# A change to a kernel

A Trainium2 kernel in raw Bass. Each change is traced through the code before it is run; then its result is given, and at the end why.

## The inputs

The reference program's inputs, by name, type and shape:

~~~text
L0_attn_z: float32 [4, 1024, 256]
L0_attn_ln_scale: float32 [256]
L0_attn_ln_bias: float32 [256]
L0_attn_w_qkv: float32 [256, 768]
L0_attn_w_proj: float32 [256, 256]
L0_attn_b_proj: float32 [256]
L0_ffn_index_b: int32 [512]
L0_ffn_index_t: int32 [512]
L0_ffn_sw1: float32 [128, 256]
L0_ffn_sb1: float32 [128]
L0_ffn_sw2: float32 [128, 256]
L0_ffn_sb2: float32 [128]
L0_ffn_sw3: float32 [256, 128]
L0_ffn_sb3: float32 [256]
L0_ffn_s_ln_g: float32 [128]
L0_ffn_s_ln_b: float32 [128]
L0_ffn_sg_w: float32 [1, 256]
L0_ffn_sg_b: float32 [1]
L0_ffn_eg_w: float32 [8, 256]
L0_ffn_eg_b: float32 [8]
L0_ffn_exp_bias: float32 [8]
L0_ffn_ew1: float32 [8, 128, 256]
L0_ffn_eb1: float32 [8, 128]
L0_ffn_ew2: float32 [8, 128, 256]
L0_ffn_eb2: float32 [8, 128]
L0_ffn_ew3: float32 [8, 256, 128]
L0_ffn_eb3: float32 [8, 256]
L0_ffn_sel_ln_g: float32 [128]
L0_ffn_sel_ln_b: float32 [128]
~~~

## The kernel

This version passes the check below. Parts that the changes do not touch are left out, as marked.

~~~python
import struct
from contextlib import ExitStack
import concourse.bass as bass
from concourse import mybir
P = 128
B, N, D = 4, 1024, 256
H, HD = 16, 16
E, F = 8, 128
M = 512
NT = N // P
KD = D // P
EPS = 1e-5
GH = 4
G = H // GH
HALF = 512
NH = N // HALF
HU = G * NH
QT = HALF // P
KR = 3 * HD
KS = HD - 2
KM = KR + KS + 2
VS = HD + 1
VW = 32
MT = M // P
PRODUCTS = [(0, 0), (1, 0), (0, 1), (1, 1)]
STACK = [(par, HD if r < 3 else KS, 64 * par + r * HD, k, q) for r, (k, q) in enumerate(PRODUCTS) for par in range(2)]
TOP = 2.0 ** 13
MAX_ROW = 2.0 ** 15
ONES = struct.unpack("<f", struct.pack("<HH", 0x3F80, 0x3F80))[0]
SL = HU * NT
NS = B * SL
LEAD = 12
SLOTS = NS + LEAD + 3
QK_LEAD = (4, 5, 6, 7)
QK_AT = (1, 2, 4, 5)
Z_AT = ((17, 19, 21, 23), (9, 11, 13, 15))
V_AT = (26, 28, 51, 53)
P_AT = (17, 19, 22, 24)
QK_NEXT_AT = (33, 35, 37, 39)
X_AT = (41, 42, 43, 44)
H_AT = (45, 46, 48, 49)
U_AT = (57, 58)
W_AT = (59, 60, 61, 62)
MT_AT = (2, 9, 17, 25, 33, 41, 49, 57)
Z_STATS = ((9, 10), (1, 2))
Y_STATS = (19, 22, 24, 26)
X_STATS = (33, 35)
U_STATS = (51, 53)
F_AT = ((4, 5), (0, 1))
D_AT = (43, 51, 14, 20)
ROWS = 16 * (1 + GH)
def ring_order():
    at = {-1: [("z", 0, i) for i in (0, 2, 1, 3)] + [("qk", 0, c, h) for c in range(2) for h in range(NH)]
          + [("v", 0, i) for i in range(4)]}
    for t in range(SLOTS):
        w, tau = divmod(t, SL)
        e = t - LEAD
        fill = []
        def add(ok, at, *keys):
            fill.extend(key for key, slot in zip(keys, at) if ok and slot == tau)
        add(1 <= w < B, QK_AT, *(("qk", w, c, h) for c in (2, 3) for h in range(NH)))
        add(w + 1 < B, Z_AT[w > 0], *(("z", w + 1, i) for i in range(4)))
        add(1 <= w < B, P_AT, *(("p", w - 1, i) for i in range(4)))
        add(w + 1 < B, V_AT, *(("v", w + 1, i) for i in range(4)))
        add(w + 1 < B, QK_NEXT_AT, *(("qk", w + 1, c, h) for c in range(2) for h in range(NH)))
        add(1 <= w < B, X_AT, *(("x", w - 1, i) for i in range(4)))
        add(1 <= w < B, H_AT, *(("h", w - 1, i) for i in range(4)))
        add(1 <= w < B, U_AT, *(("u", w - 1, i) for i in range(2)))
        add(1 <= w < B, W_AT, *(("w", w - 1, i) for i in range(4)))
        mt = [("mt", t // 8 - 1)] if tau in MT_AT and 0 <= t // 8 - 1 < B * HU else []
        pairs = [[("max", t, j) for j in js] if t < NS else [] for js in ((0, 1), (2, 3))]
        at[t] = mt + fill + pairs[0] + pairs[1] if e >= 0 else pairs[0] + mt + fill + pairs[1]
    last = B - 1
    at[SLOTS] = ([("p", last, i) for i in range(4)]
                 + [("x", last, 0), ("x", last, 2), ("h", last, 0), ("h", last, 1), ("x", last, 1), ("x", last, 3)]
                 + [("h", last, 2), ("h", last, 3), ("gate",), ("mh", 0), ("mh", 1), ("oh",), ("te", 0), ("tg",)]
                 + [("mw", i) for i in range(2)] + [("u", last, i) for i in range(2)] + [("te", 1)]
                 + [("w", last, i) for i in range(4)])
    return at
RING_AT = ring_order()
RING = [item for t in range(-1, SLOTS + 1) for item in RING_AT[t]]
R_INDEX = {item: i for i, item in enumerate(RING)}
BY_ACT = ("z", "qk", "v", "x", "u", "te", "tg")
ADDED = ("p", "h", "w")
def by_act(key):
    return key[0] in BY_ACT or key[0] in ADDED and key[1] < B - 1
TAKEN = {}
for _item in RING:
    _who = by_act(_item)
    TAKEN[_item] = (_who, sum(1 for k in TAKEN if TAKEN[k][0] == _who))
X_LOADS = [("pre", 0), ("pre", 1), ("pre", 2), ("post", 0), ("pre", 3), ("post", 1), ("post", 2), ("post", 3)]
def slots_of(tau, at):
    return [i for i, slot in enumerate(at) if slot == tau]
def max_item(t, j):
    p = (t % 8) * 2 + j // 2
    return p // (2 * QT) * 2 + j % 2, p // 2 % QT, p % 2
def max_column(t, j):
    h, qt, kh = max_item(t, j)
    return ((h % 2 * 2 + h // 2) * QT + qt) * 2 + kh
def build(nc, x, ln_params, w_q, w_k, w_v, w_proj, b_proj, index_b, index_t, sw12, sb12, sw3, sb3,
          hidden_ln, gate_w, gate_b, exp_bias, ew12, ebias12, ew3, eb3, out):
    f32, bf16, f16, i32, u32 = mybir.dt.float32, mybir.dt.bfloat16, mybir.dt.float16, mybir.dt.int32, mybir.dt.uint32
    ALU, ACT, AX = mybir.AluOpType, mybir.ActivationFunctionType, mybir.AxisListType
    x1_dram = nc.dram_tensor("x1_scratch", [B * N, D], f32, kind="Internal").ap()
    over_dram = nc.dram_tensor("reciprocal_scratch", [B * HU, GH * HALF], f32, kind="Internal").ap()
# ... lines 106 to 109 left out
    with ExitStack() as ctx:
        def sb(name, shape, dt=f32):
            return ctx.enter_context(nc.sbuf_tensor(name, shape, dt))
        def sem(name):
            return ctx.enter_context(nc.semaphore(name))
# ... lines 115 to 131 left out
        prob = sb("prob", [P, 2, GH, HALF])
        oT = sb("oT", [P, 2, HALF])
        wq = sb("wq", [P, KD, D])
        wk = sb("wk", [P, KD, D])
# ... lines 136 to 159 left out
        LN = ["z", "y", "x", "u", "f", "m", "g", "e", "o"]
# ... lines 161 to 200 left out
        sbuf2 = [ctx.enter_context(nc.psum_tensor(f"sc{i}", [P, 2 * HALF], f32)) for i in range(2)]
        ring = [ctx.enter_context(nc.psum_tensor(f"ring{i}", [P, HALF], f32)) for i in range(3)]
        obank = ctx.enter_context(nc.psum_tensor("obank", [P, HALF], f32))
# ... lines 204 to 248 left out
        s_av = sem("value_product_step")
        s_oT = sem("output_evacuated")
        s_total = [sem("sums_spread_first_half"), sem("sums_spread_second_half")]
        s_over = [sem("reciprocals_stored_first_half"), sem("reciprocals_stored_second_half")]
        s_rows = [sem("result_rows_first_half"), sem("result_rows_second_half")]
# ... lines 254 to 290 left out
        def expert_bank(i):
            return sbuf2[1][:, i * HALF:(i + 1) * HALF].rearrange("p (t d) -> p t d", t=2)
        def routing(e):
            return sbuf2[0][:, e % 2 * HALF:(e % 2 + 1) * HALF]
# ... lines 295 to 314 left out
        C_FIRST = 16 * len(first_loads)
        C_ALL = 16 * len(const_loads)
        PACK = [16 * len(STACK), 16 * len(STACK) * NH]
        LARGEST = [item for item in STACK if item[1] == HD]
        REST = [item for item in STACK if item[1] < HD]
        K0 = Q0 = 16 * len(LARGEST)
        def packed(a, k):
            return PACK[a] * k - (Q0 if a == 1 else K0)
        def x_count(kind, b):
            return 16 * (X_LOADS.index((kind, b)) + 1)
        @block.sync
        def _(sp):
            def load_x(b):
                sp.dma_start(x_sb[:, :, :], x_tiles[b, :, :, :]).then_inc(s_xin, 16)
            def pack_step(b, c, i):
                for n in range(2 * i, 2 * i + 2):
                    if n in (0, len(STACK)):
                        sp.wait_ge(s_second, 2 * KD * b + c + (n > 0) + 1)
                        if b > 0:
                            sp.wait_ge(s_av, SL * (b - 1) + (SL // 2 if c < 2 else SL))
                    par, dims, row, k, q = STACK[n if n < len(STACK) else (n - len(STACK)) // NH]
                    rows, h0, src = slice(row, row + dims), c // 2 * 4, slice(par * 64, par * 64 + dims * 4)
# ... lines 337 to 342 left out
            def result_rows(u):
                b, g, qh = u // HU, u % HU // NH, u % NH
                row, cols = GH * HD * (g % 2), slice(qh * HALF, (qh + 1) * HALF)
                sp.wait_ge(s_oT, u + 1)
                if u >= NH:
                    sp.wait_ge(s_recip, u - 1)
                sp.dma_start(total[:, qh, :], oT[HD:P:VW, qh, :]).then_inc(s_total[qh], 16)
                if u % HU == 0 and b > 0:
                    sp.wait_ge(r_full, R_INDEX["p", b - 1, 3] + 1)
                for i in range(GH):
                    sp.dma_start(yA[row + i * HD:row + (i + 1) * HD, g // 2, cols],
                                 oT[i * VW:i * VW + HD, qh, :]).then_inc(s_rows[qh], 16)
            def reciprocals_out(u):
                sp.wait_ge(s_recip, u + 1)
                sp.dma_start(over_dram[u, :].rearrange("(p n) -> p n", p=P), over[:, u % NH, :]).then_inc(s_over[u % NH], 16)
            def reciprocals_in(u):
                b, g, qh = u // HU, u % HU // NH, u % NH
                n = 4 * b + 2 * (g // 2) + qh
                row = GH * HD * (g % 2)
                sp.wait_ge(s_over[qh], 16 * (u // NH + 1))
                if g % 2 == 0 and n >= 2:
                    sp.wait_ge(s_div, n - 1)
                sp.dma_start(sums[row:row + GH * HD, qh, :],
                             over_dram[u, :].rearrange("(i o n) -> i o n", i=GH, o=1).to_broadcast([GH, HD, HALF]))\
                  .then_inc(s_rows[qh], 16)
            sp.dma_start(x_sb[:, 0:4, :], x_tiles[0, :, 0:4, :]).then_inc(s_xhalf, 16)
            sp.dma_start(x_sb[:, 4:8, :], x_tiles[0, :, 4:8, :]).then_inc(s_xin, 16)
# ... lines 370 to 408 left out
            for t in range(SLOTS):
                w, tau = divmod(t, SL)
                if tau in MT_AT and 0 <= t // 8 - 1 < B * HU:
                    u = t // 8 - 1
                    g, qh = u % HU // NH, u % NH
                    sp.wait_ge(rv_free, TAKEN["mt", u][1] + 1)
                    first = g * GH // 2
                    for par in range(2):
                        for j in range(2):
                            row = 64 * par + KM - 2 + j
                            sp.dma_start(qp[row:row + 1, qh, first:first + 2, :],
                                         mp[GH // 2 * QT * par:GH // 2 * QT * (par + 1), u % 2, j, :])\
                              .then_inc(s_mrow[u % 2], 16)
                for u in range(B * HU):
                    first = 8 * u + 8 + LEAD + (4 if u % HU == 0 else 1)
                    if t == first and u < B * HU - 1:
                        result_rows(u)
                    if t == first + 3 and u < B * HU - 1:
                        reciprocals_out(u)
                    if t == first + 4 and u < B * HU - 1:
                        reciprocals_in(u)
                if w < B and 12 <= tau < 24:
                    pack_step(w, 2, tau - 12)
                if w + 1 < B and 46 <= tau < 58:
                    pack_step(w + 1, 0, tau - 46)
                if 1 <= w < B and tau == 11:
                    if w + 1 < B:
                        sp.wait_ge(s_norm["z"], w + 2)
                    else:
                        sp.wait_ge(s_x1, w - 1)
                    load_x(w - 1)
# ... lines 440 to 460 left out
            last = B - 1
            sp.wait_ge(s_av, NS)
            sp.dma_start(we12, ew12.rearrange("(k p) e f -> p k e f", p=P)).then_inc(s_we, 16)
            sp.dma_start(we3, ew3).then_inc(s_we, 16)
# ... lines 465 to 473 left out
        def _(pool):
# ... lines 475 to 477 left out
            pool.wait_ge(s_iota, 1)
            nc.gpsimd.affine_select(out=ident[:, :], in_=ident[:, :], compare_op=ALU.not_equal, fill=1.0,
                                    base=0, pattern=[[-1, P]], channel_multiplier=1).then_inc(s_made, 1)
            nc.gpsimd.memset(vaug[:, :, :, :], 0.0).then_inc(s_small, 1)
# ... lines 482 to 487 left out
            def step(ins):
                nonlocal steps
                ins.then_inc(s_pool, 1)
                steps += 1
                pool.wait_ge(s_pool, steps)
            def rstd_of(k, n, t0, T, a):
                pool.wait_ge(s_mean[k], n + 1)
                step(nc.gpsimd.tensor_scalar(lv[k][:, t0:t0 + T], mv[k][:, t0:t0 + T, 1], 1.0, EPS, ALU.mult, ALU.add))
                nc.gpsimd.tensor_tensor(rstd[k][:, a, t0:t0 + T], lv[k][:, t0:t0 + T], mhalf[:, 0:T], ALU.pow)\
                    .then_inc(s_rstd[k], 1)
            def mean_of(k, n, a, width):
                half = st6[k == "z"]
                mean0, sq0, mean1, sq1 = half[:, :, 1], half[:, :, 2], half[:, :, 4], half[:, :, 5]
                pool.wait_ge(s_stats[k], n + 1)
                nc.gpsimd.tensor_tensor(sum_m[:, :], mean0, mean1, ALU.add)
                nc.gpsimd.tensor_tensor(dif_m[:, :], mean0, mean1, ALU.subtract)
                step(nc.gpsimd.tensor_tensor(sum_q[:, :], sq0, sq1, ALU.add))
                nc.gpsimd.tensor_scalar(neg[k][:, a, :], sum_m[:, :], -0.5, 0.0, ALU.mult, ALU.add)
                nc.gpsimd.tensor_scalar(sum_q[:, :], sum_q[:, :], 1.0 / width, 0.0, ALU.mult, ALU.add)
                step(nc.gpsimd.tensor_tensor(dif_q[:, :], dif_m[:, :], dif_m[:, :], ALU.mult))
                step(nc.gpsimd.tensor_scalar(dif_q[:, :], dif_q[:, :], 0.25, 0.0, ALU.mult, ALU.add))
                nc.gpsimd.tensor_tensor(mv[k][:, :, 1], sum_q[:, :], dif_q[:, :], ALU.add).then_inc(s_mean[k], 1)
            def neg_of(k, a):
                step(nc.gpsimd.tensor_scalar(neg[k][:, a, :], mv[k][:, :, 0], -1.0, 0.0, ALU.mult, ALU.add))
            def scaled(dst, src, k, a, scale, width):
                for t in range(NT):
                    ins = nc.gpsimd.tensor_scalar(dst[:, t, 0:width], src[:, t, 0:width], neg[k][:, a, t:t + 1],
                                                  scale[:, t:t + 1], ALU.add, ALU.mult)
                return ins
# ... lines 517 to 530 left out
            def z_with_bias(b):
                a = b
                pool.wait_ge(s_xin, x_count("post", b))
                if b > 0:
                    pool.wait_ge(s_res, b)
                    pool.wait_ge(s_x1st, 16 * b)
                scaled(x1, x_sb, "z", a, rstd["z"][:, a, :], D).then_inc(s_zs, 1)
                pool.wait_ge(s_zs, b + 1)
                nc.gpsimd.tensor_tensor(x1[:, :, :], x1[:, :, :],
                                        bproj[:, :].rearrange("p (o d) -> p o d", o=1).to_broadcast([P, NT, D]),
                                        ALU.add).then_inc(s_zb, 1)
            def add(kind, b, i):
                pool.wait_ge(ra_free, TAKEN[kind, b, i][1] + 1)
                if kind == "p" and i == 0:
                    pool.wait_ge(s_zb, b + 1)
                t = slice(2 * i, 2 * i + 2)
                if kind == "p":
                    nc.gpsimd.tensor_tensor(x1[:, t, :], x1[:, t, :], zn[:, t, :], ALU.add).then_inc(s_added[kind], 1)
                else:
                    nc.gpsimd.tensor_tensor(hid[:, t, :], hid[:, t, :], {"h": b12, "w": b3}[kind][:, :]
                                            .rearrange("p (o d) -> p o d", o=1).to_broadcast([P, 2, D]),
                                            ALU.add).then_inc(s_added[kind], 1)
            def over_sums(b, kk, qh):
                u = HU * b + (2 * kk + 1) * NH + qh
                cols = slice(qh * HALF, (qh + 1) * HALF)
                pool.wait_ge(s_rows[qh], ROWS * (u // NH + 1))
                nc.gpsimd.tensor_tensor(yA[:, kk, cols], yA[:, kk, cols], sums[:, qh, :], ALU.mult).then_inc(s_div, 1)
            def second_part(b, c):
                n = 2 * KD * b + c
                pool.wait_ge(s_part, 2 * n + 2)
                nc.gpsimd.tensor_tensor(parts[:, c % 2, 1, :], qkf[:, :], parts[:, c % 2, 0, :], ALU.subtract)\
                    .then_inc(s_second, 1)
            def scatter(i):
                for c in range(2 * i, 2 * i + 2):
                    nc.gpsimd.indirect_dma_start(out_rows,
                                                 bass.IndirectOffsetOnAxis(ap=idx[:, c:c + 1].bitcast(u32), axis=0),
                                                 mhid[:, c, :], None).then_inc(s_scat, 16)
# ... lines 568 to 670 left out
        def _(sc):
            def take_r(*key):
                sc.wait_ge(r_full, R_INDEX[key] + 1)
                return ring[R_INDEX[key] % 3]
            def evac_T(dst, key, i, scale=1.0, bias=0.0):
                kk, h = i // NH, i % NH
                src = take_r(*key)
                nc.scalar.activation(dst[:, kk, h * HALF:(h + 1) * HALF], src[:, :], ACT.Identity, scale=scale,
                                     bias=bias).then_inc(ra_free, 1)
            def ring_item(key):
                kind, b = key[0], key[1]
                if kind == "z":
                    i = key[2]
                    if i == 0 and b == 1:
                        sc.wait_ge(s_lead, 4)
                    elif i == 0 and b > 1:
                        sc.wait_ge(r_full, R_INDEX["qk", b - 1, 3, 1] + 1)
                    evac_T(zT, key, i, lnp[:, 0, i // NH:i // NH + 1], lnp[:, 1, i // NH:i // NH + 1])
                elif kind == "qk":
                    c, h = key[2], key[3]
                    n = 2 * KD * b + c
                    half = slice(h * HALF, (h + 1) * HALF)
                    i = NH * (c - 2) + h
                    if n >= 2 and b == 0:
                        sc.wait_ge(s_lead, i + 1)
                        src, taken, count = sbuf2[i // 2][:, i % 2 * HALF:(i % 2 + 1) * HALF], s_leadfree, i + 1
                    else:
                        src, taken, count = take_r(*key), ra_free, TAKEN[key][1] + 1
                    if h == 0 and n == 0:
                        sc.wait_ge(s_scale, 1)
                    if h == 0 and n >= 1:
                        sc.wait_ge(s_second, n)
                    if h == 0 and n >= 2:
                        sc.wait_ge(s_pack[c % 2], packed(c % 2, n // 2))
                        if n == 2:
                            sc.wait_ge(s_k0, K0)
                        if n == 3:
                            sc.wait_ge(s_q0, Q0)
                    nc.scalar.activation(qkf[:, half], src[:, :], ACT.Identity, scale=scale[:, c % 2:c % 2 + 1]).then_inc(taken, 1)
                    sc.wait_ge(taken, count)
                    nc.scalar.activation(parts[:, c % 2, 0, half], qkf[:, half], ACT.Copy).then_inc(s_part, 1)
                elif kind == "v":
                    i = key[2]
                    src = take_r(*key)
                    if i == 0 and b >= 2:
                        sc.wait_ge(s_av, SL * (b - 1))
                    if i == 0 and b == 0:
                        sc.wait_ge(s_vset, 1)
                    nc.scalar.activation(
                        vaug[:, b % 2, 2 * i:2 * i + 2, 0:VS * H].rearrange("p t (h c) -> p t h c", c=VS)[:, :, :, 0:HD],
                        src[:, :].rearrange("p (t h d) -> p t h d", t=2, h=H), ACT.Copy).then_inc(ra_free, 1)
                elif kind == "x":
                    evac_T(yT, key, key[2])
                elif kind == "u":
                    evac_T(yT, key, key[2], hln[:, 0:1], hln[:, 1:2])
                elif kind in ADDED:
                    src = take_r(*key)
                    if kind == "p" and key[2] == 0:
                        sc.wait_ge(r_full, R_INDEX["z", min(b + 2, B - 1), 3] + 1)
                    elif kind == "h" and key[2] == 0 and b > 0:
                        sc.wait_ge(s_out, 16 * b)
                    elif kind == "w" and key[2] == 0:
                        sc.wait_ge(s_hc, 4 * b + 4)
                    dst = zn if kind == "p" else hid
                    nc.scalar.activation(dst[:, 2 * key[2]:2 * key[2] + 2, :].rearrange("p t d -> p (t d)"), src[:, :],
                                         ACT.Copy).then_inc(ra_free, 1)
            def tanh(n, t0, T):
                nc.scalar.activation(act[:, t0:t0 + T, :], hid[:, t0:t0 + T, 0:F], ACT.Tanh, scale=0.5)\
                    .then_inc(s_he, 1)
# ... lines 740 to 750 left out
            for part in range(2):
                if part == 0:
                    sc.wait_ge(s_part, 4)
                else:
                    sc.wait_ge(s_second, 2)
                for par, dims, row, k, q in LARGEST:
                    if par == 0 and q == part:
                        nc.scalar.dma_start(qp[row:row + dims, 0, 0:4, :],
                                            parts[par * 64:par * 64 + dims * 4, 1, q, 0:HALF]).then_inc(s_q0, 16)
                for i in range(2 * part, 2 * part + 2):
                    ring_item(("v", 0, i))
            sc.wait_ge(s_const, C_ALL)
            for t in range(SLOTS):
                w, tau = divmod(t, SL)
                e = t - LEAD
                for key in RING_AT[t]:
                    if by_act(key):
                        ring_item(key)
                if t in QK_LEAD:
                    i = QK_LEAD.index(t)
                    ring_item(("qk", 0, 2 + i // NH, i % NH))
                for a in range(2):
                    if 0 <= e < NS:
                        if e == 0 and a == 0:
                            sc.wait_ge(s_power, 4)
                        if e >= 2 and a == 0:
                            sc.wait_ge(s_av, e - 1)
                        sc.wait_ge(s_full, 2 * e + a + 1)
                        nc.scalar.activation(prob[:, e % 2, 2 * a:2 * a + 2, :].rearrange("p g n -> p (g n)"),
                                             sbuf2[a][:, :], ACT.Exp, scale=unscale[:, 0:1]).then_inc(s_free, 1)
                if e % 8 == 0 and 0 < e <= NS:
                    u = e // 8 - 1
                    sc.wait_ge(s_av, 8 * u + 8)
                    if u >= NH:
                        sc.wait_ge(s_rows[u % NH], ROWS * (u // NH))
                    nc.scalar.activation(oT[:, u % 2, :], obank[:, :], ACT.Copy).then_inc(s_oT, 1)
                if 1 <= w < B and tau in (48, 51):
                    i = int(tau == 51)
                    sc.wait_ge(s_added["h"], 4 * (w - 1) + 2 * i + 2)
                    tanh(2 * (w - 1) + i, 4 * i, 4)
            last = B - 1
            for key in RING_AT[SLOTS]:
                if key[0] == "x":
                    ring_item(key)
            for kk in range(KD):
                sc.wait_ge(s_tfull, kk + 1)
                nc.scalar.activation(zT[:, kk, 0:M], sbuf2[0][:, kk * M:(kk + 1) * M], ACT.Identity)\
                    .then_inc(s_tfree, 1)
            sc.wait_ge(rv_free, TAKEN["gate",][1] + 1)
            nc.scalar.activation(gexp[:, :, :], gate[:, :, :], ACT.Tanh, scale=0.5).then_inc(s_ge, 1)
            sc.wait_ge(rv_free, TAKEN["oh",][1] + 1)
            nc.scalar.activation(ohT, ohTb[0:E, :], ACT.Copy).then_inc(s_oh, 1)
            sc.wait_ge(rv_free, TAKEN["h", last, 3][1] + 1)
            tanh(2 * last, 0, NT)
# ... lines 805 to 813 left out
            def evac_hidden(dst, key, width, g):
                src = take_r(*key)
                nc.scalar.activation(dst, src[:, 0:width], ACT.Identity, scale=hln[:, g:g + 1], bias=hln[:, g + 1:g + 2])\
                    .then_inc(ra_free, 1)
# ... lines 818 to 823 left out
        def _(pe):
            def open_r(*key):
                i = R_INDEX[key]
                if i >= 3:
                    by_act, n = TAKEN[RING[i - 3]]
                    pe.wait_ge(ra_free if by_act else rv_free, n + 1)
                return ring[i % 3]
            def open_s(i):
                if i >= 2:
                    pe.wait_ge(s_free, i - 1)
                else:
                    pe.wait_ge(s_leadfree, 2 * i + 2)
                return sbuf2[i % 2]
            def transpose_in(key, src, kk, h):
                dst = open_r(*key)
                for t in range(4):
                    ins = nc.tensor.transpose(dst[:, t * P:(t + 1) * P], src[:, 4 * h + t, kk * P:(kk + 1) * P],
                                              ident[:, :])
                ins.then_inc(r_full, 1)
            def project(key, src, i, w, kd):
                dst = open_r(*key)
                for t in range(2 * i, 2 * i + 2):
                    for k in range(kd):
                        ins = nc.tensor.matmul(dst[:, (t - 2 * i) * D:(t - 2 * i + 1) * D], src[:, k, t * P:(t + 1) * P],
                                               w[:, k, :], start=(k == 0), stop=(k == kd - 1))
                ins.then_inc(r_full, 1)
            def keys_or_queries(dst, c, h):
                w, mt = (wk, wq)[c % 2], c // 2
                for k in range(KD):
                    ins = nc.tensor.matmul(dst[:, :], w[:, k, mt * P:(mt + 1) * P], zT[:, k, h * HALF:(h + 1) * HALF],
                                           start=(k == 0), stop=(k == KD - 1))
                return ins
            def ring_item(key):
                kind, b = key[0], key[1]
                if kind == "z":
                    if b == 0 and key[2] == 0:
                        pe.wait_ge(s_zhalf, 1)
                    if key[2] == (1 if b == 0 else 0):
                        pe.wait_ge(s_norm["z"], b + 1)
                    transpose_in(key, zn, key[2] // NH, key[2] % NH)
                elif kind == "qk":
                    c, h = key[2], key[3]
                    if c == 0 and h == 0 and b == 0:
                        pe.wait_ge(ra_free, TAKEN["z", 0, 2][1] + 1)
                    if c == 0 and h == (1 if b == 0 else 0):
                        pe.wait_ge(ra_free, TAKEN["z", b, 3][1] + 1)
                    keys_or_queries(open_r(*key), c, h).then_inc(r_full, 1)
                elif kind == "v":
                    if key[2] == 0:
                        pe.wait_ge(ra_free, TAKEN["z", b, 3][1] + 1)
                    project(key, zT, key[2], wv, KD)
                elif kind == "p":
                    if key[2] % 2 == 0:
                        pe.wait_ge(s_div, 4 * b + 3 + key[2] // 2)
                    project(key, yA, key[2], wp, KD)
                elif kind == "x":
                    if key[2] == 0:
                        pe.wait_ge(s_norm["x"], b + 1)
                    if key[2] == 1 and b == B - 1:
                        pe.wait_ge(s_norm["x"], B + 1)
                    transpose_in(key, zn, key[2] // NH, key[2] % NH)
                elif kind == "h":
                    if key[2] == 0:
                        pe.wait_ge(ra_free, TAKEN["x", b, 2 if b == B - 1 else 3][1] + 1)
                    if key[2] == 2 and b == B - 1:
                        pe.wait_ge(ra_free, TAKEN["x", b, 3][1] + 1)
                    project(key, yT, key[2], w12, KD)
                elif kind == "u":
                    if key[2] == 0:
                        pe.wait_ge(s_norm["u"], b + 1)
                    transpose_in(key, act, 0, key[2])
                elif kind == "w":
                    if key[2] == 0:
                        pe.wait_ge(ra_free, TAKEN["u", b, 1][1] + 1)
                    project(key, yT, key[2], w3, 1)
# ... lines 899 to 910 left out
            for t in range(SLOTS):
                e = t - LEAD
                def max_products(js):
                    u = t // 8
                    g, qh = u % HU // NH, u % NH
                    if t % (SL // 2) == 0 and js[0] == 0:
                        k = t // (SL // 2)
                        if k == 0:
                            pe.wait_ge(s_k0, K0)
                            pe.wait_ge(s_q0, Q0)
                        else:
                            pe.wait_ge(s_pack[0], packed(0, k + 1))
                            pe.wait_ge(s_pack[1], packed(1, k + 1))
                    if t == SL // HU and js[0] == 0:
                        pe.wait_ge(s_pack[1], packed(1, 1))
                    for j in js:
                        h, qt, kh = max_item(t, j)
                        rows, h = slice(64 * (h % 2), 64 * (h % 2) + KR), (g * GH + h) // 2
                        dst = open_r("max", t, j)
                        nc.tensor.matmul(dst[:, :], qp[rows, qh, h, qt * P:(qt + 1) * P],
                                         kp[rows, h, kh * HALF:(kh + 1) * HALF],
                                         start=True, stop=True).then_inc(r_full, 1)
                def scores(a):
                    u, kt = e // 8, e % 8
                    g, qh = u % HU // NH, u % NH
                    dst = open_s(2 * e + a)
                    if e == 0 and a == 0:
                        pe.wait_ge(s_fixed, 64)
                        pe.wait_ge(s_pack[0], packed(0, 1))
                    if kt == 0 and a == 0:
                        pe.wait_ge(s_mrow[u % 2], 64 * (u // 2 + 1))
                    h = g * GH // 2 + a
                    for j in range(2):
                        rows = slice(64 * j, 64 * j + KM)
                        ins = nc.tensor.matmul(dst[:, j * HALF:(j + 1) * HALF], kp[rows, h, kt * P:(kt + 1) * P],
                                               qp[rows, qh, h, :], start=True, stop=True)
                    ins.then_inc(s_full, 1)
                def value_product(v):
                    u, kt = v // 8, v % 8
                    b, g = u // HU, u % HU // NH
                    if kt == 0 and u > 0:
                        pe.wait_ge(s_oT, u)
                    if v % SL == 0:
                        pe.wait_ge(ra_free, TAKEN["v", b, 3][1] + 1)
                    pe.wait_ge(s_free, 2 * v + 2)
                    for i in range(GH):
                        c0 = (g * GH + i) * VS
                        ins = nc.tensor.matmul(obank[i * VW:(i + 1) * VW, :], vaug[:, b % 2, kt, c0:c0 + VW],
                                               prob[:, v % 2, i, :], start=(kt == 0), stop=(kt == NT - 1))
                    ins.then_inc(s_av, 1)
                def items():
                    for key in RING_AT[t]:
                        if key[0] == "mt":
                            u = key[1]
                            dst = open_r("mt", u)
                            pe.wait_ge(s_nm, u + 1)
                            nc.tensor.transpose(dst[0:GH * QT, 0:P], nm[:, u % 2, :], ident[:, :]).then_inc(r_full, 1)
                        elif key[0] != "max":
                            ring_item(key)
                if e >= 0:
                    items()
                if t < NS:
                    max_products(range(0, 2))
                if 0 <= e < NS:
                    scores(0)
                    scores(1)
                if e < 0:
                    items()
                if t in QK_LEAD:
                    i = QK_LEAD.index(t)
                    keys_or_queries(sbuf2[i // 2][:, i % 2 * HALF:(i % 2 + 1) * HALF], 2 + i // NH, i % NH)\
                        .then_inc(s_lead, 1)
                if 0 <= e - 1 < NS:
                    value_product(e - 1)
                if t < NS:
                    max_products(range(2, 4))
            last = B - 1
            row = GH * HD
            def last_p(i, ts):
                dst = open_r("p", last, i) if ts[0] == 0 else ring[R_INDEX["p", last, i] % 3]
                for t in ts:
                    out_t, m = dst[:, t * D:(t + 1) * D], slice((2 * i + t) * P, (2 * i + t + 1) * P)
                    nc.tensor.matmul(out_t, yA[:, 0, m], wp[:, 0, :], start=True, stop=False)
                    if i < 2:
                        ins = nc.tensor.matmul(out_t, yA[:, 1, m], wp[:, 1, :], start=False, stop=True)
                    else:
                        m4 = slice((2 * i + t) * P - HALF, (2 * i + t + 1) * P - HALF)
                        nc.tensor.matmul(out_t, yA[0:row, 1, m], wp[0:row, 1, :], start=False, stop=False)
                        ins = nc.tensor.matmul(out_t, oT[:, 1, m4], wx, start=False, stop=True)
                if ts[-1] == 1:
                    ins.then_inc(r_full, 1)
            pe.wait_ge(s_div, 4 * last + 3)
            last_p(0, (0,))
            pe.wait_ge(s_oT, B * HU)
            for c in range(GH):
                ins = nc.tensor.matmul(by_token[:, c * GH:(c + 1) * GH], oT[:, 1, c * P:(c + 1) * P], ident[:, HD:P:VW],
                                       start=True, stop=True)
            ins.then_inc(s_sum4, 1)
# ... lines 1009 to 1019 left out
            for i in range(2):
                pe.wait_ge(s_odiv, i + 1)
                last_p(2 + i, (0, 1))
            for key in RING_AT[SLOTS]:
                if key[0] == "x" or key[0] == "h" and key[2] < 3:
                    ring_item(key)
            pe.wait_ge(s_norm["m"], 1)
            pe.wait_ge(s_free, 2 * NS)
            for kk in range(KD):
                for t in range(MT):
# ... lines 1030 to 1050 left out
            def broadcast(e, c0, width):
                nc.tensor.matmul(routing(e)[:, 0:width], pickb[:, e, :], ohTb[:, c0:c0 + width], start=True, stop=True)\
                    .then_inc(s_bc, 1)
            def open_tiles(i, bias):
                for t in range(2):
                    m = slice((2 * i + t) * P, (2 * i + t + 1) * P)
                    nc.tensor.matmul(expert_bank(i)[:, t, :], ohT[:, m], bias[:, :], start=(t == 0), stop=False,
                                     skip_group_check=True)
            def add_tiles(i, lhs, w, stop):
                for t in range(2):
                    m = slice((2 * i + t) * P, (2 * i + t + 1) * P)
                    ins = nc.tensor.matmul(expert_bank(i)[:, t, :], lhs[:, m], w, start=False, stop=stop,
                                           skip_group_check=True)
                return ins
# ... lines 1065 to 1077 left out
            def hidden_T(key, t0, T):
                dst = open_r(*key)
                for t in range(T):
                    ins = nc.tensor.transpose(dst[:, t * P:(t + 1) * P], mact[:, t0 + t, :], ident[:, :])
                ins.then_inc(r_full, 1)
            def mask_hidden(i, es):
                for e in es:
                    if E * i + e >= 2:
                        pe.wait_ge(s_zm, E * i + e - 1)
                    broadcast(e, i * 2 * P, 2 * P)
            def routed_out(i):
                dst = open_r("mw", i)
                for t in range(2):
                    m = slice((2 * i + t) * P, (2 * i + t + 1) * P)
                    ins = nc.tensor.matmul(dst[:, t * D:(t + 1) * D], gT[:, m], w3[:, 0, :], start=True, stop=True)
                ins.then_inc(r_full, 1)
            def expert_out(i):
                open_tiles(i, ebo)
                for e in range(E):
                    pe.wait_ge(s_zm, E * i + e + 1)
                    ins = add_tiles(i, zm[:, e, :], we3[:, e, :], e == E - 1)
                    if i == 0:
                        mask_hidden(1, (e,))
                ins.then_inc(s_mof, 1)
# ... lines 1102 to 1121 left out
        def _(ve):
            def take_r(*key):
                ve.wait_ge(r_full, R_INDEX[key] + 1)
                return ring[R_INDEX[key] % 3]
            def stats_of(k, src, t0, T, width):
                for t in range(t0, t0 + T):
                    ins = nc.vector.bn_stats(st6[k == "z"][:, t, :], src[:, t, 0:width])
                return ins
            def mean_of(k, n, t0, T):
                ve.wait_ge(s_stats[k], n + 1)
                for t in range(t0, t0 + T):
                    ins = nc.vector.bn_aggr(mv[k][:, t, :], st6[k == "z"][:, t, :])
                ins.then_inc(s_mean[k], 1)
            def stats(k, src, n, t0, T, width):
                stats_of(k, src, t0, T, width).then_inc(s_stats[k], 1)
                mean_of(k, n, t0, T)
            def normalize(k, n, dst, src, t0, T, width):
                ve.wait_ge(s_rstd[k], n + 1)
                for t in range(t0, t0 + T):
                    ins = nc.vector.tensor_scalar(dst[:, t, 0:width], src[:, t, 0:width], mv[k][:, t, 0:1],
                                                  rstd[k][:, 0, t:t + 1], ALU.subtract, ALU.mult)
                ins.then_inc(s_norm[k], 1)
            def add_bias(key, t, dst, bias):
                src = take_r(*key)
                return nc.vector.tensor_tensor(dst[:, t:t + 2, :], src[:, :].rearrange("p (t d) -> p t d", t=2),
                                               bias[:, :].rearrange("p (o d) -> p o d", o=1)
                                               .to_broadcast([P, 2, D]), ALU.add).then_inc(rv_free, 1)
            def add_x1(b, i):
                src = take_r("p", b, i)
                if i == 0:
                    ve.wait_ge(s_zb, b + 1)
                nc.vector.tensor_tensor(x1[:, 2 * i:2 * i + 2, :], src[:, :].rearrange("p (t d) -> p t d", t=2),
                                        x1[:, 2 * i:2 * i + 2, :], ALU.add).then_inc(rv_free, 1)
            def gate_first(n, a, h1):
                ve.wait_ge(s_he, n + 1)
                nc.vector.scalar_tensor_tensor(a, a, 1.0, h1, ALU.add, ALU.mult).then_inc(s_hc, 1)
            def gate_second(n, a, h2):
                ve.wait_ge(s_hc, 2 * n + 1)
                nc.vector.scalar_tensor_tensor(a, a, 0.5, h2, ALU.mult, ALU.mult).then_inc(s_hc, 1)
            def gate_product(n, a, h1, h2):
                gate_first(n, a, h1)
                gate_second(n, a, h2)
                ve.wait_ge(s_hc, 2 * n + 2)
            def gated(n, t0, T):
                gate_product(n, act[:, t0:t0 + T, :], hid[:, t0:t0 + T, 0:F], hid[:, t0:t0 + T, F:2 * F])
            def reciprocals(u):
                qh = u % NH
                ve.wait_ge(s_total[qh], 16 * (u // NH + 1))
                if u >= NH:
                    ve.wait_ge(s_over[qh], 16 * (u // NH))
                nc.vector.reciprocal(over[:, qh, :], total[:, qh, :]).then_inc(s_recip, 1)
            def second_part(b, c):
                n = 2 * KD * b + c
                ve.wait_ge(s_part, 2 * n + 2)
                nc.vector.tensor_tensor(parts[:, c % 2, 1, :], qkf[:, :], parts[:, c % 2, 0, :], ALU.subtract)\
                    .then_inc(s_second, 1)
            def ring_item(key):
                kind = key[0]
                if kind == "max":
                    t, j = key[1], key[2]
                    u, n = t // 8, max_column(t, j)
                    src = take_r(*key)
                    nc.vector.tensor_reduce(mx[:, u % 2, n:n + 1], src[:, :], AX.X, ALU.max).then_inc(rv_free, 1)
                    if t % 8 == 7 and j == 3:
                        ve.wait_ge(rv_free, TAKEN[key][1] + 1)
                        nc.vector.tensor_reduce(nm[:, u % 2, :], mx[:, u % 2, :].rearrange("p (n k) -> p n k", k=2),
                                                AX.X, ALU.max, negate=True).then_inc(s_nm, 1)
                elif kind == "mt":
                    u = key[1]
                    src = take_r(*key)
                    nc.vector.tensor_scalar(mp[:, u % 2, 0, :], src[0:GH * QT, 0:P], 1.0 / MAX_ROW, None, ALU.mult)\
                        .then_inc(s_m1, 1)
                    ve.wait_ge(s_m1, u + 1)
                    nc.vector.scalar_tensor_tensor(mp[:, u % 2, 1, :], src[0:GH * QT, 0:P], 1.0 / MAX_ROW,
                                                   mp[:, u % 2, 0, :], ALU.mult, ALU.subtract).then_inc(rv_free, 1)
# ... lines 1197 to 1216 left out
            ve.wait_ge(s_bound, 2)
            nc.vector.tensor_reduce(wmax[:, :], sbuf2[0][:, 0:2 * D].rearrange("p (a d) -> p a d", a=2), AX.X, ALU.max)\
                .then_inc(s_wmax, 1)
            ve.wait_ge(s_idxin, 32)
# ... lines 1221 to 1240 left out
            nc.vector.tensor_tensor(wmax[:, 0:1], power[:, 0:1], power[:, 1:2], ALU.mult).then_inc(s_power, 1)
            ve.wait_ge(s_power, 2)
            nc.vector.reciprocal(wmax[:, 1:2], wmax[:, 0:1]).then_inc(s_power, 1)
            ve.wait_ge(s_power, 3)
            nc.vector.tensor_scalar(unscale[:, 0:1], wmax[:, 1:2], 0.25 / TOP ** 2, None, ALU.mult).then_inc(s_power, 1)
            for c in range(2):
                second_part(0, c)
            ve.wait_ge(s_const, C_ALL)
            for t in range(SLOTS):
                w, tau = divmod(t, SL)
                e = t - LEAD
                for key in RING_AT[t]:
                    if key[0] == "mt" or e < 0 and key[0] == "max" and key[2] < 2:
                        ring_item(key)
                if w + 1 < B:
                    for i in slots_of(tau, Z_STATS[w > 0]):
                        if i == 0:
                            ve.wait_ge(s_xin, x_count("pre", w + 1))
                            ve.wait_ge(s_rstd["z"], w + 1)
                        ins = stats_of("z", x_sb, 4 * i, 4, D)
                        if i == 1:
                            ins.then_inc(s_stats["z"], 1)
                if 2 <= w <= B:
                    for i in slots_of(tau, F_AT[w == B]):
                        ve.wait_ge(s_added["w"], 4 * (w - 2) + 2 * i + 2)
# ... lines 1266 to 1272 left out
                        ve.wait_ge(s_added["p"], 4 * (w - 1) + i + 1)
                        if i == 0 and w > 1:
                            ve.wait_ge(s_mean["f"], w - 1)
                        ins = stats_of("y", x1, 2 * i, 2, D)
                        if i == 3:
                            ins.then_inc(s_stats["y"], 1)
                    for i in slots_of(tau, X_STATS):
                        ve.wait_ge(s_x1, w)
                        ins = stats_of("x", x1, 4 * i, 4, D)
                        if i == 1:
                            ins.then_inc(s_stats["x"], 1)
                for u in range(B * HU - 1):
                    if t == 8 * u + 8 + LEAD + (6 if u % HU == 0 else 3):
                        reciprocals(u)
                if t == SLOTS - 5:
                    ve.wait_ge(s_rows[1], ROWS * (B * HU // NH - 1))
                    half = yA[0:GH * HD, KD - 1, HALF:N]
                    nc.vector.tensor_tensor(half, half, sums[0:GH * HD, 1, :], ALU.mult).then_inc(s_div64, 1)
                if 1 <= w < B and tau in (50, 53):
                    n = int(tau == 53)
                    gate_first(2 * (w - 1) + n, act[:, 4 * n:4 * n + 4, :], hid[:, 4 * n:4 * n + 4, 0:F])
                    gate_second(2 * (w - 1) + n, act[:, 4 * n:4 * n + 4, :], hid[:, 4 * n:4 * n + 4, F:2 * F])
                if 1 <= w < B:
                    for i in slots_of(tau, U_STATS):
                        if i == 0:
                            ve.wait_ge(s_mean["x"], w)
                        ve.wait_ge(s_hc, 4 * (w - 1) + 2 * i + 2)
                        ins = stats_of("u", act, 4 * i, 4, F)
                        if i == 1:
                            ins.then_inc(s_stats["u"], 1)
                for key in RING_AT[t]:
                    if key[0] == "max" and (e >= 0 or key[2] >= 2):
                        ring_item(key)
            last = B - 1
            ve.wait_ge(s_wide, 1)
            nc.vector.tensor_copy(pickb[0:E, :, :], pick).then_inc(s_pickb, 1)
            ve.wait_ge(s_sum4, 1)
            ve.wait_ge(s_over[1], 16 * (B * HU // NH - 1))
            nc.vector.reciprocal(over[:, 1, :], by_token).then_inc(s_over4, 1)
            ve.wait_ge(s_over4, 1)
            for h in range(2):
                nc.vector.tensor_copy(sums[:, 1, h * HALF // 2:(h + 1) * HALF // 2].rearrange("p (n r) -> p n r", r=VW),
                                      over[:, 1, 2 * h * GH:2 * (h + 1) * GH].rearrange("p (n o) -> p n o", o=1)
                                      .to_broadcast([P, 2 * GH, VW])).then_inc(s_over4, 1)
            add_x1(last, 0)
            for h in range(2):
                ve.wait_ge(s_spread, h + 1)
                cols = slice(h * HALF // 2, (h + 1) * HALF // 2)
                nc.vector.tensor_tensor(oT[:, 1, cols], oT[:, 1, cols], by_row[h], ALU.mult).then_inc(s_odiv, 1)
            for i in range(4):
                h = i // 2
# ... lines 1324 to 1362 left out
            for c in range(MT):
                ins = nc.vector.max(top8[:, c, :], gsel[:, c, :])
            ins.then_inc(s_g, 1)
            ve.wait_ge(s_g, 4)
# ... lines 1367 to 1403 left out
            def expert_hidden(i):
                gate_product(2 * B - 1 + 1 + i, mact[:, MT + 2 * i:MT + 2 * i + 2, :], expert_bank(i)[:, :, 0:F],
                             expert_bank(i)[:, :, F:2 * F])
                stats("e", mact[:, MT:2 * MT, :], i, 2 * i, 2, F)
            def expert_norm(i):
                normalize("e", i, mact[:, MT:2 * MT, :], mact[:, MT:2 * MT, :], 2 * i, 2, F)
            def masked_hidden(i, e):
                m = slice(i * 2 * P, (i + 1) * 2 * P)
                if e == 0:
                    ve.wait_ge(ra_free, TAKEN["te", i][1] + 1)
                ve.wait_ge(s_bc, E + E * i + e + 1)
                nc.vector.tensor_tensor(zm[:, e, m], eT[:, m], routing(e)[:, 0:2 * P], ALU.mult).then_inc(s_zm, 1)
            def combine(i):
                ve.wait_ge(s_mof, i + 1)
                ve.wait_ge(s_mw, i + 1)
                for c in range(2 * i, 2 * i + 2):
                    ins = nc.vector.scalar_tensor_tensor(mhid[:, c, :], expert_bank(i)[:, c - 2 * i, :], wt2[:, c, 1:2],
                                                         mhid[:, c, :], ALU.mult, ALU.add)
                ins.then_inc(s_mix, 1)
            def routed_result(i):
                half = slice(2 * i, 2 * i + 2)
                normalize("o", i, mhid, mhid, 2 * i, 2, D)
                ve.wait_ge(s_norm["o"], i + 1)
                nc.vector.tensor_tensor(mhid[:, half, :], mhid[:, half, :], xg[:, half, :], ALU.add).then_inc(s_mres, 1)
# ... lines 1428 to 1459 left out
def kernel(L0_attn_z, L0_attn_ln_scale, L0_attn_ln_bias, L0_attn_w_qkv, L0_attn_w_proj, L0_attn_b_proj,
# ... lines 1461 to 1468 left out
    def tiles_of_8_heads(w):
        return w.reshape(D, 2, 4, 2, HD).transpose(0, 1, 3, 4, 2).reshape(D, D)
# ... lines 1471 to 1491 left out
    args = [nc.dram_tensor(k, a.shape, mybir.dt.from_np(a.dtype), kind="ExternalInput").ap()
            for k, a in arrays.items()]
    args.append(nc.dram_tensor("out", (B, N, D), mybir.dt.float32, kind="ExternalOutput").ap())
# ... lines 1495 to 1498 left out
~~~

## The check

Each version is built for the chip and then run in the instruction-level simulator with its race detector on. The run must end, and the outputs must be finite and agree with the reference within bounds. A version can fail by a data race, a semaphore race, a deadlock, NaN or inf, wrong values, a read of memory that it has not written, or a refusal by the build. The simulator fills memory that was never written with NaN and refuses most reads of bytes that still belong to an earlier tile.

## Change 1, to the kernel above

~~~diff
--- before.py
+++ after.py
@@ -47,7 +47,7 @@
 X_STATS = (33, 35)
 U_STATS = (51, 53)
 F_AT = ((4, 5), (0, 1))
-D_AT = (43, 51, 14, 20)
+D_AT = (44, 52, 15, 21)
 ROWS = 16 * (1 + GH)
 def ring_order():
     at = {-1: [("z", 0, i) for i in (0, 2, 1, 3)] + [("qk", 0, c, h) for c in range(2) for h in range(NH)]
@@ -69,7 +69,7 @@
         add(1 <= w < B, W_AT, *(("w", w - 1, i) for i in range(4)))
         mt = [("mt", t // 8 - 1)] if tau in MT_AT and 0 <= t // 8 - 1 < B * HU else []
         pairs = [[("max", t, j) for j in js] if t < NS else [] for js in ((0, 1), (2, 3))]
-        at[t] = mt + fill + pairs[0] + pairs[1] if e >= 0 else pairs[0] + mt + fill + pairs[1]
+        at[t] = pairs[0] + pairs[1] + mt + fill if e >= 0 else pairs[0] + mt + fill + pairs[1]
     last = B - 1
     at[SLOTS] = ([("p", last, i) for i in range(4)]
                  + [("x", last, 0), ("x", last, 2), ("h", last, 0), ("h", last, 1), ("x", last, 1), ("x", last, 3)]
@@ -420,7 +420,7 @@
                                          mp[GH // 2 * QT * par:GH // 2 * QT * (par + 1), u % 2, j, :])\
                               .then_inc(s_mrow[u % 2], 16)
                 for u in range(B * HU):
-                    first = 8 * u + 8 + LEAD + (4 if u % HU == 0 else 1)
+                    first = 8 * u + 9 + LEAD + (4 if u % HU == 0 else 1)
                     if t == first and u < B * HU - 1:
                         result_rows(u)
                     if t == first + 3 and u < B * HU - 1:
@@ -763,6 +763,12 @@
             for t in range(SLOTS):
                 w, tau = divmod(t, SL)
                 e = t - LEAD
+                if e % 8 == 1 and 8 < e <= NS + 1:
+                    u = e // 8 - 1
+                    sc.wait_ge(s_av, 8 * u + 8)
+                    if u >= NH:
+                        sc.wait_ge(s_rows[u % NH], ROWS * (u // NH))
+                    nc.scalar.activation(oT[:, u % 2, :], obank[:, :], ACT.Copy).then_inc(s_oT, 1)
                 for key in RING_AT[t]:
                     if by_act(key):
                         ring_item(key)
@@ -778,12 +784,6 @@
                         sc.wait_ge(s_full, 2 * e + a + 1)
                         nc.scalar.activation(prob[:, e % 2, 2 * a:2 * a + 2, :].rearrange("p g n -> p (g n)"),
                                              sbuf2[a][:, :], ACT.Exp, scale=unscale[:, 0:1]).then_inc(s_free, 1)
-                if e % 8 == 0 and 0 < e <= NS:
-                    u = e // 8 - 1
-                    sc.wait_ge(s_av, 8 * u + 8)
-                    if u >= NH:
-                        sc.wait_ge(s_rows[u % NH], ROWS * (u // NH))
-                    nc.scalar.activation(oT[:, u % 2, :], obank[:, :], ACT.Copy).then_inc(s_oT, 1)
                 if 1 <= w < B and tau in (48, 51):
                     i = int(tau == 51)
                     sc.wait_ge(s_added["h"], 4 * (w - 1) + 2 * i + 2)
@@ -967,23 +967,23 @@
                             nc.tensor.transpose(dst[0:GH * QT, 0:P], nm[:, u % 2, :], ident[:, :]).then_inc(r_full, 1)
                         elif key[0] != "max":
                             ring_item(key)
-                if e >= 0:
-                    items()
                 if t < NS:
                     max_products(range(0, 2))
-                if 0 <= e < NS:
-                    scores(0)
-                    scores(1)
                 if e < 0:
                     items()
                 if t in QK_LEAD:
                     i = QK_LEAD.index(t)
                     keys_or_queries(sbuf2[i // 2][:, i % 2 * HALF:(i % 2 + 1) * HALF], 2 + i // NH, i % NH)\
                         .then_inc(s_lead, 1)
-                if 0 <= e - 1 < NS:
-                    value_product(e - 1)
+                if 0 <= e - 2 < NS:
+                    value_product(e - 2)
                 if t < NS:
                     max_products(range(2, 4))
+                if e >= 0:
+                    items()
+                if 0 <= e < NS:
+                    scores(0)
+                    scores(1)
             last = B - 1
             row = GH * HD
             def last_p(i, ts):
@@ -1250,7 +1250,7 @@
                 w, tau = divmod(t, SL)
                 e = t - LEAD
                 for key in RING_AT[t]:
-                    if key[0] == "mt" or e < 0 and key[0] == "max" and key[2] < 2:
+                    if key[0] == "mt" or key[0] == "max" and (e >= 0 or key[2] < 2):
                         ring_item(key)
                 if w + 1 < B:
                     for i in slots_of(tau, Z_STATS[w > 0]):
@@ -1282,7 +1282,7 @@
                         if i == 1:
                             ins.then_inc(s_stats["x"], 1)
                 for u in range(B * HU - 1):
-                    if t == 8 * u + 8 + LEAD + (6 if u % HU == 0 else 3):
+                    if t == 8 * u + 9 + LEAD + (6 if u % HU == 0 else 3):
                         reciprocals(u)
                 if t == SLOTS - 5:
                     ve.wait_ge(s_rows[1], ROWS * (B * HU // NH - 1))
@@ -1301,7 +1301,7 @@
                         if i == 1:
                             ins.then_inc(s_stats["u"], 1)
                 for key in RING_AT[t]:
-                    if key[0] == "max" and (e >= 0 or key[2] >= 2):
+                    if e < 0 and key[0] == "max" and key[2] >= 2:
                         ring_item(key)
             last = B - 1
             ve.wait_ge(s_wide, 1)
~~~

### Trace

1. Hunks in order:
 - `D_AT` becomes `(44, 52, 15, 21)`: slots of pool's `over_sums`, touching `yA`, `sums`, `s_div`.
 - `ring_order`: for e >= 0 an entry becomes both max pairs, then `mt`, then fill.
 - SP: `first` grows by 1, moving `result_rows`, `reciprocals_out` and `reciprocals_in`.
 - ACT: the `oT` copy moves from the end of slot e = 8u+8 to the head of slot e = 8u+9 (`obank`, `oT`, `s_av`, `s_rows`, `s_oT`).
 - PE: `value_product(e - 2)` replaces `e - 1`; items and scores go to the slot's end.
 - DVE: for e >= 0 all max items are taken at the slot's head; `reciprocals` moves by 1; the late max loop serves e < 0 only.

2. Constants: HU = 8, SL = 64, NS = 256, LEAD = 12, SLOTS = 271. So t runs 0..270 and e reaches 258. In the final partial window w = 4, tau runs 0..14.

3. Ring order. Does PE issue in `RING` order? For e >= 0 PE does max 0,1, value product, max 2,3, then items, matching `pairs[0] + pairs[1] + mt + fill`. For e < 0 both keep the old order, and t = 11 to t = 12 switches on both sides together. DVE's head loop walks `RING_AT[t]` in order, so its `rv_free` counts match `TAKEN`. ACT takes fills in the same relative order. `R_INDEX` and `TAKEN` are rebuilt from `RING`.

4. Can the three ring banks lock up? A fill waits on a max of its own slot, which DVE takes first. Max 2 or 3 of the next slot may wait on a fill that ACT takes in slot t-1 before its Exp. `value_product` now sits between the pairs and needs `s_free >= 2 * v + 2` with v = e-2, so Exp of e-2: ACT issued that two slots back. No wait points forward here.

5. `prob`, two buffers. Exp e writes `prob[:, e % 2, ...]` after `s_av >= e - 1`, the increment of `value_product(e-2)`. PE issues that product in slot e before `scores(0)`, so Exp e, which also needs `s_full >= 2 * e + a + 1`, cannot block it. First trip: e = 2, v = 0, `s_av` 1. Last: v = 255 at e = 257, t = 269, inside the loop. Closed.

6. `obank`. The copy for u = 0 falls at e = 9 and waits `s_av >= 8`; v = 7 is issued in PE's slot e = 9. PE's v = 8 at e = 10 waits `s_oT >= 1`. No bank conflict: the semaphores order write, read and overwrite, which is the bank guarding the PSUM page of the Trainium skill requires. Last: e = 257 gives u = 31, t = 269. PE's `s_oT >= B * HU` is reachable.

7. `oT` reuse. The copy of u waits `s_rows[u % NH] >= ROWS * (u // NH)`: 80 per unit, made of four 16s from the row DMAs and one from `reciprocals_in`. For u = 31 that is 80*15, the odd units through 29; `reciprocals_in(29)` is at t = 8*29+26 = 258, before 269. For u = 30 it needs unit 28, in at 250, before 261. Closed.

8. SP order. For ordinary u, `first` = 8u+22, out at +3, in at +4; DVE's `reciprocals` at 8u+24. The copy is at 8u+21. For u % 8 == 0 they are 8u+25, +28, +29 and DVE at +27; u = 8b starts at tau 25, after p 3 at tau 24, which its `r_full` wait wants. The next unit begins at tau 30. Last used, u = 30: 262, 264, 265, 266, all below 271.

9. Can `pack_step` hang? At tau 12 of w >= 1, n = 0 waits `s_av >= SL*(b-1) + SL`, that is 64w, met by v = 64w-1 at e = 64w+1, so PE slot tau 13. SP is now one slot short and stalls. What PE needs by then: `s_mrow` of u = 8w for scores at tau 12, issued by SP at tau 9; ACT's copy at tau 13 needs `reciprocals_in(8w-3)` at tau 2. Both precede tau 12, so the stall resolves. The c < 2 wait, 64w+32, is met at tau 45 against tau 46. The DMA lines of `pack_step` are partly left out.

10. `sums` reuse. `reciprocals_in` for g even waits `s_div >= n - 1`. u = 8b at tau 29 needs 4b-1, produced at tau 15; u = 8b+1 at 34 needs 4b, tau 21; u = 8b+4 at 58 needs 4b+1, tau 44; u = 8b+5 at tau 2 of the next window needs 4b+2, tau 52. Fine for middle batches. The reads follow the arrivals: in at 42, 50, 10, 18 against 44, 52, 15, 21.

11. Does `D_AT` fit the final window? The entries map by arrival to kk = 0 (44, 52 of window b) and kk = 1 (15, 21 of window b+1). For b = 3, kk = 1, qh = 0 is u = 30, which falls in w = 4. Before the change tau 14 is t = 270 = SLOTS-1, exactly the last slot. Now tau 15 is t = 271, outside `range(SLOTS)`.

12. Who needs that step? PE after the loop: `pe.wait_ge(s_div, 4 * last + 3)`, so 15. The only printed increment of `s_div` is in `over_sums`. Counts: batches 0..2 give 12; batch 3 gives 13 and 14 at tau 44 and 52; the fifteenth is u = 30. DVE's finish at `SLOTS - 5` increments `s_div64`, not `s_div`, and covers u = 29 only.

13. Is that step issued from the slot loop or from pool's tail? The pool loop is left out. Circumstantial: the original needs only NS+LEAD+1 slots for the last value product and `oT` copy, and `reciprocals_in(30)` was at 265; among the printed schedules, only an entry at tau 14 of w = 4 uses the third extra slot, t = 270. `SLOTS` is not changed by the diff. If the tail called it explicitly, the move would be harmless. This correction tempers step 11: a likely fault, not one the printed lines prove.

14. The DVE move. Max now precedes stats and gates in the slot, and PE's max products precede items. Y statistics at tau 19, 22, 24, 26 wait on p adds from 17, 19, 22, 24; p 2 at 22 wants `s_div` 4b+4 from pool's tau 21. The order stays forward. DVE operands are unchanged, and no allocation grows.

15. Forecast. Data ordering holds through `s_av`, `s_oT`, `s_rows` and `s_free`. The one likely break is the last `over_sums`: if scheduled by `D_AT` in the loop, its slot 271 never comes, `s_div` stops at 14 and PE waits for 15 for ever. A hang is the first failure expected; a pass would rest on an explicit tail call in the unprinted pool lines.

Verdict before the run: it deadlocks (chance of passing: 36 in 100).

### Result

The version deadlocked.

~~~text
DeadlockException: Deadlock detected!
simulate(): machine quiescent with 22 timeline(s) still parked — deadlock:
  core 0 I-11899: parked on SemWait { wait: SyncWait { sync_type: semaphore, id: 192, ant_name: Some("last_sums_by_token"), wait_mode: sem_ge_imm, wait_value: Some(1), wait_reg: None }, receive_overhead_ns: 11 }
  core 0 I-1502: parked on SemWait { wait: SyncWait { sync_type: semaphore, id: 131, ant_name: Some("mean_y"), wait_mode: sem_ge_imm, wait_value: Some(4), wait_reg: None }, receive_overhead_ns: 35 }
  core 0 I-3338: parked on SemWait { wait: SyncWait { sync_type: semaphore, id: 118, ant_name: Some("ring_filled"), wait_mode: sem_ge_imm, wait_value: Some(1175), wait_reg: None }, receive_overhead_ns: 8 }
[cut]
~~~

## Trying a fix

Steps 11 to 13 found it. The run settles their doubt: DVE's `last_sums_by_token` 1 lies behind PE's `s_div` 15. `ring_filled` 1175 is ACT's `("x", last, 0)`; `mean_y` 4 is likely pool's tail. The third entry of `D_AT` must be 14, within `SLOTS`.

~~~diff
--- before.py
+++ after.py
@@ -48,5 +48,5 @@
 U_STATS = (51, 53)
 F_AT = ((4, 5), (0, 1))
-D_AT = (44, 52, 15, 21)
+D_AT = (44, 52, 14, 21)
 ROWS = 16 * (1 + GH)
 def ring_order():
~~~

Slot 14 of window 4 is t = 270, the last in `range(SLOTS)`, so the fifteenth `s_div` increment is issued. It follows `reciprocals_in(30)` at 266; in earlier windows tau 14 follows tau 10 and precedes p at 17. The `s_rows` wait still orders the data, and all counts stay. A fault in the tail could still be hidden, and the pool loop is unprinted, but the other moves look ordered, so a pass is likely. Chance of passing: 88 in 100.

The patched version passed the check.

The pass confirms the arithmetic of the try: with the third entry at 14, the fifteenth `s_div` increment that PE waits for comes. That the entry must be 14 is too strict: 14 is the latest slot that the loop has in window 4 while `SLOTS` is unchanged. It was not run on a chip. The patch cures the fault and adds no wait. It gives up the one-slot delay of that entry, so this `over_sums` sits four slots after its `reciprocals_in` instead of five. Pool's loop is left out; that it reads `D_AT` this way is borne out by the two runs, but not printed.

## Why change 1 failed

The deciding rule is PE's wait after the slot loop, `pe.wait_ge(s_div, 4 * last + 3)`: each increment it counts must be issued, by a slot that exists or by code outside the loop. Before the change the entry of 14 fell on the last slot of `range(SLOTS)`, with none to spare; the entry of 15 asks for t = 271, which the loop never reaches. A chip would hang too: the printed code and the two runs leave the wait without its fifteenth increment, and the Trainium skill's page on debugging hangs lists unsatisfiable semaphore waits as a cause.

The trace in hindsight. Step 11 decided it, and step 12 tied it to the wait for 15; both hold. One detail of step 4 is false, without bearing on the verdict: from e >= 0 on, max 3 never waits on a fill, since the item three places before it in the ring is always max 0 of its own slot; it is max 2 that can wait on the previous slot's fill.

Step 13 rested on Pool's left-out loop, inferring its use of `D_AT` from the otherwise unused slot t = 270. The parked waits, together with that one entry moved back being enough to pass, settle the doubt: no tail call supplied the missing increment. Step 9 left the DMA lines of `pack_step` open; the patched version keeps those lines and passes, so the simulator finds no fault there. The trace named no second fault, and the runs showed none.

To carry over. When a change delays work inside a loop over fixed slots, compute the absolute slot of the last trip of every shifted entry, the partial final window included, and compare it with the loop bound. Then count the increments that remain for each wait after the loop.
